# A change to a kernel

A Trainium2 kernel in Tile for eight cores. Each change is traced through the code before it is run; then its result is given, and at the end why.

## The inputs

From the reference program:

~~~python
kernel_name = 'mk_conv_attn_hybrid_d2_conv_nhwc512_r2_d53e91'
~~~

The reference program's inputs, by name, type and shape, before any split over the cores:

~~~text
x: bfloat16 [4, 32, 32, 256]
L0_conv_W_theta: bfloat16 [256, 32]
L0_conv_b_theta: bfloat16 [32]
L0_conv_W_phi: bfloat16 [256, 32]
L0_conv_b_phi: bfloat16 [32]
L0_conv_W_g: bfloat16 [256, 32]
L0_conv_b_g: bfloat16 [32]
L0_conv_W_out: bfloat16 [32, 256]
L0_conv_b_out: bfloat16 [256]
L1_attn_w_qkv: bfloat16 [768, 256]
L1_attn_w_out: bfloat16 [256, 256]
L1_attn_b_out: bfloat16 [256]
L1_ffn_W_gate: bfloat16 [256, 16]
L1_ffn_W1: bfloat16 [16, 256, 512]
L1_ffn_W2: bfloat16 [16, 512, 256]
~~~

## The kernel

This version passes the check below.

~~~python
import numpy as np
from concourse import bass, mybir
from concourse.libnrt import PhysicalAddress, get_dma_mask_from_physical, logical_to_physical_core_id
F16 = mybir.dt.float16
F32 = mybir.dt.float32
BF = mybir.dt.bfloat16
I32 = mybir.dt.int32
U32 = mybir.dt.uint32
AF = mybir.ActivationFunctionType
OP = mybir.AluOpType
AX = mybir.AxisListType
ET = mybir.EngineType
TB = 128
NOVF = 7
SCR = 1152
NCOL = SCR + TB
def input_shard_spec():
    return {"x": (("core_a", "core_b"), None, None, None)}
def _consts():
    c16 = np.zeros((128, 432), np.float16)
    c16[:, 0:128] = np.eye(128)
    c16[:, 128:256] = np.triu(np.ones((128, 128)), 1)
    for p in range(128):
        c16[p, 256 + p // 8] = 0.125
    c16[:, 272:288] = np.arange(16)
    c16[:, 288:296] = np.arange(128)[:, None] + 128 * np.arange(8)[None, :]
    c16[:, 304:432] = 2 * np.eye(128)
    return c16
def _peer(arm, r):
    dst = logical_to_physical_core_id(arm.logical - arm.logical % 8 + r, arm.node_id_4)
    pa = PhysicalAddress.from_phys(dst)
    return {"pid": pa.pnc, "routing_id": pa.rid, "dma_engine_mask": get_dma_mask_from_physical(arm.pa.phys, dst)}
def kernel(tc, ins, outs):
    nc = tc.nc
    T, A, V, G = nc.tensor, nc.scalar, nc.vector, nc.gpsimd
    import ml_dtypes
    c16_d = nc.inline_tensor(_consts(), name="c16_d")
    idb_d = nc.inline_tensor(np.eye(128).astype(ml_dtypes.bfloat16), name="idb_d")
    iota_d = nc.inline_tensor(np.tile(2 * np.arange(1024), (128, 1)).astype(np.float16), name="iota_d")
    o7_d = nc.inline_tensor(np.repeat(np.arange(NOVF), 16)[None, :].astype(np.float32), name="o7_d")
    pid = nc.partition_id([ET.SP])
    hb = pid % 2
    ob = 1 - hb
    with (
        tc.sbuf_pool(name="sb", bufs=1) as sb,
        tc.sbuf_pool(name="wk", bufs=2) as wk,
        tc.psum_pool(name="pu", bufs=2) as pu,
        tc.psum_pool(name="pg", bufs=4) as pg,
    ):
        def unit():
            return pu.tile([128, 2, 512], F32, name="u")
        def gbank(dt=F32):
            return pg.tile([128, 512 if dt == F32 else 1024], dt, name="g", tag="g")
        ones = sb.tile([128, 128], F16, name="ones")
        V.memset(ones[:], 1.0)
        sx = sb.tile([128, 1152], F16, name="sx")
        rx = sb.tile([128, 1152], F16, name="rx")
        Z = sb.tile([128, 4, 32], F16, name="Z")
        Zp = sb.tile([128, 4, 32], F16, name="Zp")
        every = sb.tile([128, 7, 1024], BF, name="every")
        A.preload_act_table_set("natural_log_exp_and_others")
        x_d = ins["x"][0].rearrange("h w c -> (h w) c")
        x = sb.tile([128, 8, 256], BF, name="x", tag="xx")
        idb = sb.tile([128, 128], BF, name="idb")
        nc.gpsimd.dma_start(out=idb[:], in_=idb_d[:, :])
        for i, r0 in enumerate((hb * 512, ob * 512)):
            nc.sync.dma_start(out=x[:, 4 * i:4 * i + 4], in_=x_d[bass.ds(r0, 512)].rearrange("(j p) c -> p j c", p=128))
        wtp = sb.tile([128, 3, 2, 32], BF, name="wtp")
        bcol = sb.tile([128, 2], BF, name="bcol")
        bg = sb.tile([32, 1], BF, name="bg")
        for i, n in enumerate(("theta", "phi", "g")):
            nc.scalar.dma_start(out=wtp[:, i], in_=ins[f"L0_conv_W_{n}"].rearrange("(k p) f -> p k f", p=128))
        for i, n in enumerate(("theta", "phi")):
            nc.scalar.dma_start(out=bcol[:, i:i + 1], in_=ins[f"L0_conv_b_{n}"][None, :, None].to_broadcast([4, 32, 1]))
        c16 = sb.tile([128, 432], F16, name="c16")
        nc.sync.dma_start(out=c16[:], in_=c16_d[:, :])
        idh, tri, avg, io16, sid, id2 = c16[:, 0:128], c16[:, 128:256], c16[:, 256:272], c16[:, 272:288], c16[:, 288:296], c16[:, 304:432]
        wo0 = sb.tile([33, 256], BF, name="wo0")
        nc.sync.dma_start(out=bg[:], in_=ins["L0_conv_b_g"][:, None])
        nc.sync.dma_start(out=wo0[0:32], in_=ins["L0_conv_W_out"][:, :])
        nc.sync.dma_start(out=wo0[32:33], in_=ins["L0_conv_b_out"][None, :])
        wr = sb.tile([128, 5, 256], BF, name="wr")
        for i, r0 in enumerate((hb * 128, ob * 128, 256 + hb * 128, 256 + ob * 128, 512 + hb * 128)):
            nc.sync.dma_start(out=wr[:, i], in_=ins["L1_attn_w_qkv"][bass.ds(r0, 128)])
        wor = sb.tile([128, 2, 2, 128], BF, name="wor")
        for i, r0 in enumerate((hb * 128, ob * 128)):
            nc.sync.dma_start(out=wor[:, :, i], in_=ins["L1_attn_w_out"][:, bass.ds(r0, 128)].rearrange("(k p) c -> p k c", p=128))
        bo1 = sb.tile([1, 256], BF, name="bo1")
        nc.sync.dma_start(out=bo1[:], in_=ins["L1_attn_b_out"][None, :])
        wg = sb.tile([128, 2, 16], BF, name="wg")
        nc.sync.dma_start(out=wg[:], in_=ins["L1_ffn_W_gate"].rearrange("(k p) e -> p k e", p=128))
        iota = sb.tile([128, 1024], F16, name="iota")
        o7 = sb.tile([1, NOVF, 16], F32, name="o7")
        nc.sync.dma_start(out=iota[:], in_=iota_d[:, :])
        nc.sync.dma_start(out=o7[:], in_=o7_d.rearrange("a (i e) -> a i e", e=16))
        W1 = sb.tile([128, 16, 2, 512], BF, name="W1")
        W2 = sb.tile([128, 16, 4, 256], BF, name="W2")
        def load_experts(lo, hi):
            for e in range(lo, hi, 4):
                nc.sync.dma_start(out=W1[:, e:e + 4], in_=ins["L1_ffn_W1"][e:e + 4].rearrange("e (k p) h -> p e k h", p=128))
                nc.sync.dma_start(out=W2[:, e:e + 4], in_=ins["L1_ffn_W2"][e:e + 4].rearrange("e (k p) h -> p e k h", p=128))
        load_experts(0, 8)
        onesb = sb.tile([1, 128], BF, name="onesb")
        G.memset(onesb[:], 1.0)
        epsc = sb.tile([128, 1], F32, name="epsc")
        V.memset(epsc[:], 1e-5)
        V.memset(every[:, 0:4], 0.0)
        G.memset(every[:, 4:7], 0.0)
        with tc.collective(replica_groups=[list(range(8))], shared_outs=[rx[:], Zp[:], every[:]], sems=9) as cc:
            _body(**locals())
def _body(tc, nc, T, A, V, G, cc, outs, sb, wk, unit, gbank, sx, rx, Z, Zp, every, x, idb, wtp, bcol, bg, idh, tri, avg, io16, sid, id2,
          wo0, wr, wor, bo1, wg, iota, o7, W1, W2, ones, onesb, epsc, load_experts, **_):
    s_x, s_z, *s_o = cc.sems
    def warm(n, lhsT=None):
        p = gbank()
        lhsT = ones[:] if lhsT is None else lhsT
        for i in range(n):
            m = T.matmul(p[0:lhsT.shape[-1]], lhsT=lhsT, rhs=ones[:, None, :].to_broadcast([128, 4, 128]), start=True, stop=True)
            tc.keep_in_program_order(m)
    warm(7)
    xT = sb.tile([128, 2, 1024], BF, name="xT", tag="x4")
    for half in range(2):
        p = gbank(BF)
        for k in range(2):
            for j in range(4):
                T.transpose(p[:, (4 * k + j) * 128:(4 * k + j + 1) * 128], x[:, half * 4 + j, k * 128:(k + 1) * 128], idb[:])
        V.tensor_copy(xT[:, 0, half * 512:(half + 1) * 512], p[:, 0:512])
        A.copy(xT[:, 1, half * 512:(half + 1) * 512], p[:, 512:1024])
    wrep = sb.tile([128, 2, 2, 4, 32], BF, name="wrep")
    for i in range(2):
        V.tensor_copy(wrep[:, i], wtp[:, i, :, None, :].to_broadcast([128, 2, 4, 32]))
    bf32 = sb.tile([128, 2], F32, name="bf32")
    V.tensor_copy(bf32[:], bcol[:, 0:2])
    th = sb.tile([128, 512], F16, name="th")
    ph = sb.tile([128, 1024], F16, name="ph")
    for i, half in ((0, 0), (1, 0), (1, 1)):
        p = gbank()
        for k in range(2):
            T.matmul(p[:], lhsT=wrep[:, i, k].rearrange("p r f -> p (r f)"), rhs=xT[:, k, half * 512:half * 512 + 512], start=k == 0, stop=k == 1)
        dst = (th if i == 0 else ph)[:, half * 512:half * 512 + 512]
        if half == 0 and i == 1:
            V.tensor_scalar(dst, p[:], bf32[:, i:i + 1], None, OP.add)
        else:
            A.activation(dst, p[:], AF.Identity, bias=bf32[:, i:i + 1])
    ga = sb.tile([128, 8, 33], F16, name="ga")
    G.memset(ga[:, :, 32:33], 1.0)
    bgl = sb.tile([32, 33], BF, name="bgl")
    wa = sb.tile([33, 257], F16, name="wa")
    def values(_):
        p = gbank()
        for c in range(8):
            for k in range(2):
                T.matmul(p[:, c * 32:c * 32 + 32], lhsT=xT[:, k, c * 128:c * 128 + 128], rhs=wtp[:, 2, k], start=k == 0, stop=k == 1)
        A.copy(ga[:, :, 0:32], p[:, 0:256].rearrange("p (c f) -> p c f", f=32))
        G.memset(bgl[:], 0.0)
        G.tensor_copy(bgl[:, 32:33], bg[:])
        G.memset(wa[0:32, 256:257], 0.0)
        G.memset(wa[32:33, 256:257], 1.0)
        G.tensor_copy(wa[0:32, 0:256], wo0[0:32])
        p = gbank()
        T.matmul(p[0:33, 0:256], lhsT=bgl[:], rhs=wo0[0:32], start=True, stop=True)
        V.tensor_tensor(wa[32:33, 0:256], p[32:33, 0:256], wo0[32:33], OP.add)
    t = sb.tile([128, 4, 256], F32, name="t")
    mv = sb.tile([128, 4, 2], F32, name="mv")
    rstd = sb.tile([128, 4], F32, name="rstd")
    xn = sb.tile([128, 4, 256], F16, name="xn", tag="n2")
    xnT = sx[:, 0:1024].rearrange("p (k n) -> p k n", k=2)
    xlT = sx[:, 1024:1152].rearrange("p (k n) -> p k n", k=2)
    def ln_stats(src, mv, rstd, c):
        st = wk.tile([128, 6], F32, name="st", bufs=4)
        V.bn_stats(st[:], src[:, c])
        V.bn_aggr(mv[:, c], st[:])
        lv = wk.tile([128, 1], F32, name="lv", bufs=4)
        A.activation(lv[:], mv[:, c, 1:2], AF.Ln, bias=epsc[:])
        A.activation(rstd[:, c:c + 1], lv[:], AF.Exp, scale=-0.5)
    def run(order, **stages):
        for w in order.split():
            stages[w[:-1]](int(w[-1]))
    es, ts = {}, {}
    def l0_scores(c):
        u = unit()
        for j in range(2):
            r = 32 * ((2 * c + j) % 4)
            T.matmul(u[:, j], lhsT=th[r:r + 32, c * 128:c * 128 + 128], rhs=ph[r:r + 32, j * 512:j * 512 + 512], start=True, stop=True)
        nm = wk.tile([128, 1], F32, name="nm", bufs=4)
        V.reduce_max(nm[:], u[:], AX.XY, negate=True)
        es[c] = e = wk.tile([128, 8, 128], F16, name="e0", bufs=3)
        A.activation(e[:].rearrange("p m n -> p (m n)"), u[:].rearrange("p j n -> p (j n)"), AF.Exp, bias=nm[:])
    def turn(c):
        p = gbank(F16)
        for m in range(8):
            T.transpose(p[:, m * 128:m * 128 + 128], es[c][:, m], idh)
        ts[c] = eT = wk.tile([128, 8, 128], F16, name="eT", bufs=3)
        return p, eT
    def l0_turn(c):
        p, eT = turn(c)
        if c % 2:
            V.tensor_copy(eT[:].rearrange("p m n -> p (m n)"), p[:])
        else:
            A.copy(eT[:].rearrange("p m n -> p (m n)"), p[:])
    def l0_pv(c):
        es[c] = p = gbank() if c < 2 else unit()[:, 0]
        for m in range(8):
            T.matmul(p[0:33, 0:128], lhsT=ga[:, m], rhs=ts[c][:, m], start=m == 0, stop=m == 7)
        ts[c] = oT = wk.tile([33, 128], F16, name="oT", bufs=3)
        V.tensor_copy(oT[:], p[0:33, 0:128])
    def l0_out(c):
        p, oT = es[c], ts[c]
        T.matmul(p[:, 128:385], lhsT=oT[:], rhs=wa[:], start=True, stop=True)
        rc = wk.tile([128, 1], F32, name="rc")
        V.reciprocal(rc[:], p[:, 384:385])
        V.scalar_tensor_tensor(t[:, c], p[:, 128:384], rc[:], x[:, c], OP.mult, OP.add)
        ln_stats(t, mv, rstd, c)
    def l0_norm(c):
        V.tensor_scalar(xn[:, c], t[:, c], mv[:, c, 0:1], rstd[:, c:c + 1], OP.subtract, OP.mult)
        p = gbank()
        pT = p[:, 0:128].bitcast(F16)
        for k in range(2):
            T.transpose(pT[:, k * 128:k * 128 + 128], xn[:, c, k * 128:k * 128 + 128], idh)
        for k in range(2):
            T.matmul(p[:, 128 + k * 16:144 + k * 16], lhsT=xn[:, c, k * 128:k * 128 + 128], rhs=avg, start=True, stop=True)
        A.copy(xnT[:, :, c * 128:c * 128 + 128], pT.rearrange("p (k n) -> p k n", k=2))
        V.tensor_copy(xlT[:, :, c * 16:c * 16 + 16], p[:, 128:160].rearrange("p (k n) -> p k n", k=2))
    wT = sb.tile([128, 5, 2, 128], BF, name="wT")
    woT = sb.tile([128, 2, 2, 128], BF, name="woT")
    def weights(j):
        p = gbank(BF)
        if j < 2:
            i0, n = ((0, 4), (4, 1))[j]
            for i in range(n):
                for k in range(2):
                    T.transpose(p[:, (i * 2 + k) * 128:(i * 2 + k + 1) * 128], wr[:, i0 + i, k * 128:(k + 1) * 128], idb[:])
            A.copy(wT[:, i0:i0 + n].rearrange("p i k c -> p (i k c)"), p[:, 0:n * 256])
        else:
            for g in range(2):
                for k in range(2):
                    T.transpose(p[:, (g * 2 + k) * 128:(g * 2 + k + 1) * 128], wor[:, k, g], idb[:])
            A.copy(woT[:].rearrange("p i k c -> p (i k c)"), p[:, 0:512])
    run("s0 s1 v0 w0 w1 h6 s2 t0 h1 s3 t1 h1 p0 t2 h1 o0 p1 h1 t3 n0 h1 o1 p2 h2 n1 o2 p3 h2 n2 o3 h5 n3",
        v=values, h=warm, s=l0_scores, t=l0_turn, p=l0_pv, o=l0_out, n=l0_norm, w=weights)
    for arm in tc.SwitchCoreId([ET.Pool], n=128):
        cc.remote_dma(rx[:], sx[:], remote_sem=s_x, **_peer(arm, arm.logical % 8 ^ 1))
    cc.wait_inc(s_x, 16, acquire=[rx[:]])
    after = sb.tile([1, 16], F16, name="after")
    nc.sync.dma_start(out=after[:], in_=rx[0:1, 0:16])
    load_experts(8, 16)
    pxnT = rx[:, 0:1024].rearrange("p (k n) -> p k n", k=2)
    pxlT = rx[:, 1024:1152].rearrange("p (k n) -> p k n", k=2)
    SC = 32 ** -0.5
    q = sb.tile([128, 2, 512], F16, name="q", tag="q2")
    kT = sb.tile([128, 1024], F16, name="kT", tag="k2")
    va = sb.tile([128, 8, 4, 33], F16, name="va")
    G.memset(va[:, :, :, 32:33], 1.0)
    for g in range(2):
        p = gbank()
        for k in range(2):
            T.matmul(p[:], lhsT=wT[:, g, k], rhs=xnT[:, k], start=k == 0, stop=k == 1)
        A.activation(q[:, g], p[:], AF.Copy, scale=SC)
    ql = sb.tile([128, 128], F16, name="ql")
    kl = sb.tile([128, 2, 128], F16, name="kl")
    def landmarks(half):
        lm = (xlT, pxlT)[half]
        p = gbank()
        for i, w in enumerate((0, 2, 3)):
            for k in range(2):
                T.matmul(p[:, i * 64:i * 64 + 64], lhsT=wT[:, w, k], rhs=lm[:, k], start=k == 0, stop=k == 1)
        hs = slice(half * 64, half * 64 + 64)
        A.activation(ql[:, hs], p[:, 0:64], AF.Copy, scale=SC)
        V.tensor_copy(kl[:, 0, hs], p[:, 64:128])
        V.tensor_copy(kl[:, 1, 64 - half * 64:128 - half * 64], p[:, 128:192])
    def keys(half):
        act = (xnT, pxnT)[half]
        p = gbank()
        for k in range(2):
            T.matmul(p[:], lhsT=wT[:, 2, k], rhs=act[:, k], start=k == 0, stop=k == 1)
        A.copy(kT[:, half * 512:half * 512 + 512], p[:])
    def vals(half):
        act = (xnT, pxnT)[half]
        p = gbank()
        for c4 in range(4):
            for k in range(2):
                T.matmul(p[:, c4 * 128:c4 * 128 + 128], lhsT=act[:, k, c4 * 128:c4 * 128 + 128], rhs=wT[:, 4, k], start=k == 0, stop=k == 1)
        V.tensor_copy(va[:, half * 4:half * 4 + 4, :, 0:32], p[:].rearrange("p (c h f) -> p c h f", c=4, h=4))
    NM1 = sb.tile([128, 2, 4, 4, 32], F16, name="NM1")
    G.memset(NM1[:], 0.0)
    nmh = [sb.tile([128, 2, 4, 4], F16, name=f"nmh{i}") for i in range(2)]
    def k1_max(i):
        half, pr = divmod(i, 2)
        u = unit()
        for j in range(2):
            r = 32 * (2 * pr + j)
            for g in range(2):
                o = 64 * (half ^ g)
                for c in range(4):
                    T.matmul(u[:, j, g * 256 + c * 64:g * 256 + c * 64 + 64], lhsT=q[r:r + 32, g, c * 128:c * 128 + 128], rhs=kl[r:r + 32, g, o:o + 64], start=True, stop=True)
        V.reduce_max(nmh[half][:, :, :, 2 * pr:2 * pr + 2].rearrange("p g c h -> p h g c"), u[:].rearrange("p j (g c m) -> p j g c m", g=2, c=4), AX.X, negate=True)
    landmarks(0)
    k1_max(0)
    keys(0)
    k1_max(1)
    vals(0)
    landmarks(1)
    weights(2)
    A2 = sb.tile([128, 4, 128], F16, name="A2")
    AT2 = sb.tile([128, 4, 128], F16, name="AT2")
    ic = sb.tile([128, 4], F32, name="ic")
    nic = sb.tile([128, 4], F32, name="nic")
    E2 = sb.tile([128, 4, 128], F32, name="E2")
    s2 = sb.tile([128, 4], F32, name="s2")
    k2p = [gbank() for _ in range(4)]
    nm2 = sb.tile([128, 4], F32, name="nm2")
    for h in range(4):
        r = 32 * h
        T.matmul(k2p[h][:, 0:128], lhsT=ql[r:r + 32], rhs=kl[r:r + 32, 0], start=True, stop=True)
    for h in range(4):
        V.reduce_max(nm2[:, h:h + 1], k2p[h][:, 0:128], AX.X, negate=True)
        A.activation(E2[:, h], k2p[h][:, 0:128], AF.Exp, bias=nm2[:, h:h + 1], accum_out=s2[:, h:h + 1])
    keys(1)
    vals(1)
    S = []
    def a2(_):
        r2 = sb.tile([128, 4], F32, name="r2")
        V.reciprocal(r2[:], s2[:])
        V.tensor_tensor(A2[:], E2[:], r2[:, :, None].to_broadcast([128, 4, 128]), OP.mult)
        p = gbank(F16)
        for h in range(4):
            T.transpose(p[:, h * 128:h * 128 + 128], A2[:, h], idh)
        A.copy(AT2[:], p[:, 0:512].rearrange("p (h c) -> p h c", h=4))
        p = gbank()
        T.matmul(p[:], lhsT=ones[:], rhs=A2[:].rearrange("p h c -> p (h c)"), start=True, stop=True)
        n1 = sb.tile([128, 4], F32, name="n1")
        V.reduce_max(n1[:], p[:].rearrange("p (h c) -> p h c", h=4), AX.X)
        V.reciprocal(ic[:], n1[:])
        V.tensor_scalar(nic[:], ic[:], -1.0, None, OP.mult)
    def s_step(i):
        p = gbank()
        a = S[-1] if i else AT2
        if i:
            T.matmul(p[:], lhsT=id2, rhs=a[:].rearrange("p h c -> p (h c)"), start=True, stop=False)
        for h in range(4):
            T.matmul(p[:, h * 128:h * 128 + 128], lhsT=a[:, h], rhs=a[:, h], start=i == 0, stop=h == 3 or i == 0)
        Sn = sb.tile([128, 4, 128], F16, name=f"S{i}", tag=f"S{i % 3}")
        pv = p[:].rearrange("p (h c) -> p h c", h=4)
        if i:
            A.copy(Sn[:], pv)
        else:
            V.tensor_tensor(Sn[:], pv, nic[:, :, None].to_broadcast([128, 4, 128]), OP.mult)
        S.append(Sn)
    Wc = sb.tile([128, 4, 32], F16, name="Wc0")
    def k3_scores(h):
        u = unit()
        r = 32 * h
        for j in range(2):
            T.matmul(u[:, j], lhsT=ql[r:r + 32], rhs=kT[r:r + 32, j * 512:j * 512 + 512], start=True, stop=True)
        nm = wk.tile([128, 1], F32, name="nm", bufs=4)
        V.reduce_max(nm[:], u[:], AX.XY, negate=True)
        es[h] = e = wk.tile([128, 8, 128], F16, name="e0", bufs=3)
        A.activation(e[:].rearrange("p m n -> p (m n)"), u[:].rearrange("p j n -> p (j n)"), AF.Exp, bias=nm[:])
    def k3_turn(h):
        p, eT = turn(h)
        if h % 2:
            V.tensor_copy(eT[:].rearrange("p m n -> p (m n)"), p[:])
        else:
            A.copy(eT[:].rearrange("p m n -> p (m n)"), p[:])
    def k3_v(h):
        p = gbank()
        for c in range(8):
            T.matmul(p[:, 0:33], lhsT=ts[h][:, c], rhs=va[:, c, h], start=c == 0, stop=c == 7)
        r3 = wk.tile([128, 1], F32, name="r3")
        V.reciprocal(r3[:], p[:, 32:33])
        V.tensor_scalar(Wc[:, h], p[:, 0:32], r3[:], None, OP.mult)
    B = [A2]
    def b_step(i):
        p = gbank()
        b = B[-1]
        T.matmul(p[:], lhsT=id2, rhs=b[:].rearrange("p h c -> p (h c)"), start=True, stop=False)
        for h in range(4):
            T.matmul(p[:, h * 128:h * 128 + 128], lhsT=S[i][:, h], rhs=b[:, h], start=False, stop=h == 3)
        Bn = sb.tile([128, 4, 128], F16, name=f"B{i}", tag=f"B{i % 2}")
        pv = p[:].rearrange("p (h c) -> p h c", h=4)
        if i % 2:
            A.copy(Bn[:], pv)
        else:
            V.tensor_copy(Bn[:], pv)
        B.append(Bn)
    def z_out(_):
        p = gbank()
        for h in range(4):
            T.matmul(p[:, h * 32:h * 32 + 32], lhsT=B[6][:, h], rhs=Wc[:, h], start=True, stop=True)
        V.tensor_tensor(Z[:], p[:, 0:128].rearrange("p (h c) -> p h c", h=4), ic[:, :, None].to_broadcast([128, 4, 32]), OP.mult)
    e1 = sb.tile([128, 2, 4, 512], F16, name="e1", tag="p8")
    nmT1 = sb.tile([128, 2, 512], F16, name="nmT1")
    rs = sb.tile([128, 2, 512], F32, name="rs", tag="x4")
    def k1_nm(g):
        V.tensor_tensor(NM1[:, g, :, :, 0], nmh[0][:, g], nmh[1][:, g], OP.min)
        p = gbank(F16)
        for c in range(4):
            T.transpose(p[:, c * 128:c * 128 + 128], NM1[:, g, c].rearrange("p h f -> p (h f)"), idh)
        A.copy(nmT1[:, g], p[:, 0:512])
    def k1_exp(i):
        g, pr = divmod(i, 2)
        u = unit()
        for j in range(2):
            r = 32 * (2 * pr + j)
            T.matmul(u[:, j], lhsT=ones[r:r + 32, :], rhs=nmT1[r:r + 32, g], start=True, stop=False)
            T.matmul(u[:, j], lhsT=kl[r:r + 32, g], rhs=q[r:r + 32, g], start=False, stop=True)
        A.activation(e1[:, g, 2 * pr:2 * pr + 2], u[:], AF.Exp)
    def k1_sum(g):
        p = gbank()
        for h in range(4):
            T.matmul(p[32 * h:32 * h + 32], lhsT=ones[:, 0:32], rhs=e1[:, g, h], start=True, stop=True)
        ls = wk.tile([128, 512], F32, name="ls", bufs=1)
        A.activation(ls[:], p[:], AF.Ln)
        A.activation(rs[:, g], ls[:], AF.Exp, scale=-1.0)
    run("h3 a0 c0 c1 h3 s0 c2 t0 b0 s1 c3 t1 b1 s2 v0 t2 b2 v1 s3 t3 v2 b3 s4 v3 b4 s5 m2 b5 z0 "
        "h1 m3 h1 n0 h1 n1 e0 e1 d0 e2 e3 d1",
        h=warm,
        c=k3_scores, a=a2, s=s_step, t=k3_turn, v=k3_v, b=b_step, z=z_out, m=k1_max, n=k1_nm, e=k1_exp, d=k1_sum)
    for arm in tc.SwitchCoreId([ET.Pool], n=128):
        cc.remote_dma(Zp[:], Z[:], remote_sem=s_z, **_peer(arm, arm.logical % 8 ^ 1))
    cc.wait_inc(s_z, 16, acquire=[Zp[:]])
    aT = sb.tile([128, 2, 512], F16, name="aT")
    def k1_z(g):
        p = gbank()
        for h in range(4):
            T.matmul(p[32 * h:32 * h + 32], lhsT=(Z, Zp)[g][:, h], rhs=e1[:, g, h], start=True, stop=True)
        V.tensor_tensor(aT[:, g], p[:], rs[:, g], OP.mult)
    run("z0 z1", z=k1_z)
    t2 = sb.tile([128, 4, 256], F32, name="t2")
    mv2 = sb.tile([128, 4, 2], F32, name="mv2")
    rstd2 = sb.tile([128, 4], F32, name="rstd2")
    xn2 = sb.tile([128, 4, 256], F16, name="xn2", tag="n2")
    xn2T = sb.tile([128, 2, 512], F16, name="xn2T", tag="k2")
    lg = sb.tile([128, 4, 16], F32, name="lgt")
    m8 = sb.tile([128, 4, 8], F32, name="m8")
    i8 = sb.tile([128, 4, 8], U32, name="i8")
    def l1_out(c):
        p = gbank()
        T.matmul(p[:, 0:256], lhsT=onesb[:], rhs=bo1[:], start=True, stop=False)
        for g in range(2):
            T.matmul(p[:, 0:256], lhsT=aT[:, g, c * 128:c * 128 + 128], rhs=woT[:, g].rearrange("p k c -> p (k c)"), start=False, stop=g == 1)
        V.tensor_tensor(t2[:, c], p[:, 0:256], t[:, c], OP.add)
        ln_stats(t2, mv2, rstd2, c)
    def l1_norm(c):
        V.tensor_scalar(xn2[:, c], t2[:, c], mv2[:, c, 0:1], rstd2[:, c:c + 1], OP.subtract, OP.mult)
        p = gbank()
        pT = p[:, 0:128].bitcast(F16)
        for k in range(2):
            T.transpose(pT[:, k * 128:k * 128 + 128], xn2[:, c, k * 128:k * 128 + 128], idh)
        A.copy(xn2T[:, :, c * 128:c * 128 + 128], pT.rearrange("p (k n) -> p k n", k=2))
        ts[c] = p
    def l1_logits(c):
        p = ts[c]
        for k in range(2):
            T.matmul(p[:, 128:144], lhsT=xn2T[:, k, c * 128:c * 128 + 128], rhs=wg[:, k], start=k == 0, stop=k == 1)
        A.copy(lg[:, c], p[:, 128:144])
        V.max(m8[:, c], lg[:, c])
        V.max_index(i8[:, c], m8[:, c], lg[:, c])
    run("o0 o1 n0 o2 n1 g0 o3 n2 g1 n3 g2 g3", o=l1_out, n=l1_norm, g=l1_logits)
    idxf = sb.tile([128, 4, 2], F16, name="idxf")
    V.tensor_copy(idxf[:], i8[:, :, 0:2])
    oh = sb.tile([128, 2, 4, 16], F16, name="oh")
    for kk in range(2):
        V.tensor_tensor(oh[:, kk], io16[:, None, :].to_broadcast([128, 4, 16]), idxf[:, :, kk:kk + 1].to_broadcast([128, 4, 16]), OP.is_equal)
    M = sb.tile([128, 4, 16], F16, name="M")
    V.tensor_tensor(M[:], oh[:, 0], oh[:, 1], OP.add)
    dl = sb.tile([128, 4, 16], F32, name="dl")
    V.tensor_tensor(dl[:], lg[:], m8[:, :, 0:1].to_broadcast([128, 4, 16]), OP.subtract)
    ex = sb.tile([128, 4, 16], F32, name="ex")
    A.activation(ex[:], dl[:], AF.Exp)
    gl = sb.tile([1, 1], F32, name="gl")
    A.activation(gl[:], ex[0:1, 0, 0:1], AF.Gelu)
    p = gbank()
    for c in range(4):
        T.matmul(p[:, 64:80], lhsT=ones[:], rhs=M[:, c], start=c == 0, stop=c == 3)
    for c in range(4):
        for c2 in range(c):
            T.matmul(p[:, c * 16:c * 16 + 16], lhsT=ones[:], rhs=M[:, c2], start=c2 == 0, stop=False)
        T.matmul(p[:, c * 16:c * 16 + 16], lhsT=tri, rhs=M[:, c], start=c == 0, stop=True)
    cnt = sb.tile([128, 17], F32, name="cnt")
    V.memset(cnt[:, 0:1], 0.0)
    V.tensor_copy(cnt[:, 1:17], p[:, 64:80])
    inc_ = sb.tile([128, 17], F32, name="incl")
    V.tensor_tensor_scan(inc_[:], cnt[:], cnt[:], 0.0, OP.add, OP.bypass)
    off = inc_[:, 0:16]
    base = sb.tile([128, 4, 16], F32, name="base")
    V.tensor_tensor(base[:], p[:, 0:64].rearrange("p (c e) -> p c e", c=4), off[:, None, :].to_broadcast([128, 4, 16]), OP.add)
    tmp = sb.tile([128, 2, 4, 16], F32, name="tmp")
    V.tensor_tensor(tmp[:], base[:, None].to_broadcast([128, 2, 4, 16]), oh[:], OP.mult)
    pos = sb.tile([128, 2, 4], F32, name="pos")
    V.reduce_sum(pos[:], tmp[:], AX.X)
    psn = sb.tile([128, 4], F32, name="psn")
    V.scalar_tensor_tensor(psn[:], pos[:, 0], -1.0, pos[:, 1], OP.mult, OP.subtract)
    pdf = sb.tile([128, 4], F32, name="pdf")
    V.tensor_tensor(pdf[:], pos[:, 0], pos[:, 1], OP.subtract)
    V.scalar_tensor_tensor(pdf[:], pdf[:], -1.0, pdf[:], OP.mult, OP.max)
    V.tensor_scalar(pos[:], pos[:], 2.0, None, OP.mult)
    rint = sb.tile([1, 17 + 2 * NOVF], I32, name="rint")
    V.tensor_copy(rint[:, 0:16], off[0:1])
    P = sb.tile([128, 4, 1024], F16, name="P", tag="p8")
    for c in range(4):
        pa = wk.tile([128, 1024], F16, name="pa", tag="e0", bufs=3)
        if c % 2:
            A.activation(pa[:], iota[:], AF.Abs, bias=psn[:, c:c + 1])
            V.tensor_scalar(P[:, c], pa[:], pdf[:, c:c + 1], None, OP.is_equal)
        else:
            V.tensor_scalar(P[:, c], iota[:], pos[:, 0, c:c + 1], None, OP.is_equal)
            V.tensor_scalar(pa[:], iota[:], pos[:, 1, c:c + 1], None, OP.is_equal)
            V.tensor_tensor(P[:, c], P[:, c], pa[:], OP.add)
    xs = sb.tile([128, 2, NCOL], F16, name="xs")
    ys = sb.tile([128, 2, NCOL], F16, name="ys")
    G.memset(xs[:, :, 1024:NCOL], 0.0)
    us = [unit(), unit()]
    warm(12, M[:, 0])
    for c in range(4):
        for half in range(2):
            for k in range(2):
                T.matmul(us[half][:, k], lhsT=xn2[:, c, k * 128:k * 128 + 128], rhs=P[:, c, half * 512:half * 512 + 512], start=c == 0, stop=c == 3)
    for half in range(2):
        A.copy(xs[:, 0, half * 512:half * 512 + 512], us[half][:, 0])
        V.tensor_copy(xs[:, 1, half * 512:half * 512 + 512], us[half][:, 1])
    sm = sb.tile([128, 4], F32, name="sm")
    V.reduce_sum(sm[:], ex[:], AX.X)
    V.reciprocal(sm[:], sm[:])
    V.tensor_tensor(ex[:], ex[:], M[:], OP.mult)
    Gt = sb.tile([128, 4, 16], F16, name="Gt")
    V.tensor_tensor(Gt[:], ex[:], sm[:, :, None].to_broadcast([128, 4, 16]), OP.mult)
    B8 = [128, 8, 16]
    Es = sb.tile(B8, F32, name="Es")
    El = sb.tile(B8, F32, name="El")
    V.tensor_tensor(Es[:], sid[:, :, None].to_broadcast(B8), off[:, None, :].to_broadcast(B8), OP.is_ge)
    V.tensor_tensor(El[:], sid[:, :, None].to_broadcast(B8), inc_[:, None, 1:17].to_broadcast(B8), OP.is_ge)
    G.tensor_tensor(Es[:], Es[:], El[:], OP.subtract)
    c1 = cnt[0:1, 1:17]
    ov = sb.tile([1, 16], F32, name="ov")
    ov2 = sb.tile([1, 16], F32, name="ov2")
    G.tensor_scalar(ov[:], c1, 128.5, None, OP.is_gt)
    for th_ in (256.5, 384.5):
        G.tensor_scalar(ov2[:], c1, th_, None, OP.is_gt)
        G.tensor_tensor(ov[:], ov[:], ov2[:], OP.add)
    oi = sb.tile([1, 16], F32, name="oi")
    V.tensor_tensor_scan(oi[:], ov[:], ov[:], 0.0, OP.add, OP.bypass)
    ox = sb.tile([1, 16], F32, name="ox")
    G.tensor_tensor(ox[:], oi[:], ov[:], OP.subtract)
    B7 = [1, NOVF, 16]
    ge = sb.tile(B7, F32, name="ge")
    V.tensor_tensor(ge[:], o7[:], ox[:, None, :].to_broadcast(B7), OP.is_ge)
    lt = sb.tile(B7, F32, name="lt")
    V.tensor_tensor(lt[:], o7[:], oi[:, None, :].to_broadcast(B7), OP.is_lt)
    sel = sb.tile(B7, F32, name="sel")
    G.tensor_tensor(sel[:], ge[:], lt[:], OP.mult)
    sA = sb.tile(B7, F32, name="sA")
    G.tensor_tensor(sA[:], o7[:], ox[:, None, :].to_broadcast(B7), OP.subtract)
    G.tensor_scalar(sA[:], sA[:], 128.0, 128.0, OP.mult, OP.add)
    cm = sb.tile([1, 16], F32, name="cm")
    G.tensor_scalar(cm[:], c1, -128.0, None, OP.add)
    V.tensor_tensor(sA[:], sA[:], cm[:, None, :].to_broadcast(B7), OP.min)
    G.tensor_tensor(sA[:], sA[:], off[0:1, None, :].to_broadcast(B7), OP.add)
    G.tensor_tensor(sA[:], sA[:], sel[:], OP.mult)
    se = sb.tile(B7, F32, name="se")
    G.tensor_tensor(se[:], sel[:], io16[0:1, None, :].to_broadcast(B7), OP.mult)
    ri = sb.tile([1, 1 + 2 * NOVF], F32, name="ri")
    V.tensor_copy(ri[:, 0:1], oi[:, 15:16])
    V.reduce_sum(ri[:, 1:1 + NOVF], sA[:], AX.X)
    V.reduce_sum(ri[:, 1 + NOVF:], se[:], AX.X)
    V.tensor_copy(rint[:, 16:], ri[:])
    def vload(ap, **kw):
        return nc.values_load_multi_w_load_instructions(ap, skip_runtime_bounds_check_because="offsets are sums of counts that add to 1024", **kw)[1]
    PT = sb.tile([128, 8, 512], F16, name="PT")
    gs = sb.tile([128, 8], F32, name="gs")
    W1s = [sb.tile([128, 2, 512], BF, name=f"W1s{i}") for i in range(2)]
    W2s = [sb.tile([128, 4, 256], BF, name=f"W2s{i}") for i in range(2)]
    def fetch(i):
        V.tensor_copy(W1s[i % 2][:], W1[:, bass.ds(exq[i], 1)].rearrange("p a k h -> p (a k) h"))
        V.tensor_copy(W2s[i % 2][:], W2[:, bass.ds(exq[i], 1)].rearrange("p a k h -> p (a k) h"))
    hov = [sb.tile([128, 4, TB], F16, name=f"hov{i}") for i in range(2)]
    def ffn1(w, o, h=None):
        u = gbank()
        for hc in range(4):
            for k in range(2):
                T.matmul(u[:, hc * 128:hc * 128 + 128], lhsT=w[:, k, hc * 128:hc * 128 + 128], rhs=xs[:, k, bass.ds(o, TB)], start=k == 0, stop=k == 1)
        h = h or wk.tile([128, 4, TB], F16, name="h")
        A.activation(h[:], u[:].rearrange("p (c n) -> p c n", c=4), AF.Gelu)
        return h
    def ffn2(w, o, h):
        y = gbank()
        for dc in range(2):
            for k in range(4):
                T.matmul(y[:, dc * 128:dc * 128 + 128], lhsT=w[:, k, dc * 128:dc * 128 + 128], rhs=h[:, k], start=k == 0, stop=k == 3)
        V.tensor_copy(ys[:, :, bass.ds(o, TB)], y[:, 0:256].rearrange("p (k n) -> p k n", k=2))
    offp = vload(rint[0:1, 0:16], engines=[ET.PE, ET.DVE], min_val=0, max_val=1024)
    (nov,) = vload(rint[0:1, 16:17], min_val=0, max_val=NOVF)
    stp = vload(rint[0:1, 17:17 + NOVF], engines=[ET.PE, ET.DVE], min_val=0, max_val=1024)
    exq = vload(rint[0:1, 17 + NOVF:], engines=[ET.DVE], min_val=0, max_val=15)
    hs = {}
    for e in range(16):
        hs[e] = ffn1(W1[:, e], offp[e])
        if e:
            ffn2(W2[:, e - 1], offp[e - 1], hs.pop(e - 1))
        if 1 <= e <= 4:
            c = e - 1
            p = unit()[:].rearrange("p a b -> p (a b)").bitcast(F16)[:, 0:1024]
            for s in range(8):
                T.transpose(p[:, s * 128:s * 128 + 128], P[:, c, s * 128:s * 128 + 128], idh)
            V.tensor_copy(PT[:, :, c * 128:c * 128 + 128], p.rearrange("p (s t) -> p s t", s=8))
        elif e == 5:
            u = unit()[:, 0]
            for s in range(8):
                for c in range(4):
                    T.matmul(u[:, s * 16:s * 16 + 16], lhsT=P[:, c, s * 128:s * 128 + 128], rhs=Gt[:, c], start=c == 0, stop=c == 3)
            V.tensor_tensor(Es[:], Es[:], u[:, 0:128].rearrange("p (s e) -> p s e", s=8), OP.mult)
            V.reduce_sum(gs[:], Es[:], AX.X)
        elif e in (9, 11):
            fetch((e - 9) // 2)
    def overflow(i, w2, o, h):
        if i == NOVF:
            ffn2(w2, o, h)
            return
        with tc.If(nov > i) as c:
            if i >= 2:
                fetch(i)
            h2 = ffn1(W1s[i % 2], stp[i], hov[i % 2])
            ffn2(w2, o, h)
            overflow(i + 1, W2s[i % 2], stp[i], h2)
        with c.Else():
            ffn2(w2, o, h)
    overflow(0, W2[:, 15], offp[15], hs.pop(15))
    ysl = sb.tile([128, 8, 256], F16, name="ysl", tag="xx")
    for s4 in range(2):
        p = gbank(F16)
        for i in range(4):
            s = 4 * s4 + i
            for k in range(2):
                T.transpose(p[:, (2 * i + k) * 128:(2 * i + k + 1) * 128], ys[:, k, s * 128:s * 128 + 128], idh)
            if s % 2:
                A.activation(ysl[:, s], p[:, i * 256:i * 256 + 256], AF.Copy, scale=gs[:, s:s + 1])
            else:
                V.tensor_scalar(ysl[:, s], p[:, i * 256:i * 256 + 256], gs[:, s:s + 1], None, OP.mult)
    oc = sb.tile([128, 1024], BF, name="oc", tag="q2")
    acc = [unit(), unit()]
    for s in range(6):
        for c in range(4):
            T.matmul(acc[c // 2][:, c % 2, 0:256], lhsT=PT[:, s, c * 128:c * 128 + 128], rhs=ysl[:, s], start=s == 0, stop=False)
    o_d = outs[0].rearrange("b h w c -> (b h w) c").rearrange("(r j p) c -> p r j c", p=128, j=4)
    for c in range(4):
        p = acc[c // 2][:, c % 2, 0:256]
        for s in (6, 7):
            T.matmul(p, lhsT=PT[:, s, c * 128:c * 128 + 128], rhs=ysl[:, s], start=False, stop=s == 7)
        V.tensor_tensor(oc[:, c * 256:c * 256 + 256], p, t2[:, c], OP.add)
    for arm in tc.SwitchCoreId([ET.Pool], n=512):
        r = arm.logical % 8
        if r:
            cc.remote_dma(every[:, r - 1], oc[:], remote_sem=s_o[r - 1], **_peer(arm, 0))
        else:
            for k in range(7):
                cc.wait_inc(s_o[k], 16 if k < 3 else 8, acquire=[every[:, k]])
    for r, eng in ((0, nc.sync), (1, nc.sync), (2, nc.scalar), (3, nc.sync), (4, nc.scalar), (5, nc.sync), (6, nc.scalar), (7, nc.sync)):
        src = every[:, r - 1] if r else oc[:]
        eng.dma_start(out=o_d[:, r], in_=src.rearrange("p (j c) -> p j c", j=4))
~~~

## The check

Each version is built for the chip and then run in the instruction-level simulator with its race detector on. The run must end, and the outputs must be finite and agree with the reference within bounds. A version can fail by a data race, a semaphore race, a deadlock, NaN or inf, wrong values, a read of memory that it has not written, or a refusal by the build. The simulator fills memory that was never written with NaN and refuses most reads of bytes that still belong to an earlier tile. Tile gives a tile its slot at its first write; tiles of one tag take their slots in the order in which the code first writes them, while other ready work may be reordered; a deadlock over slots is found when the kernel is built.

## Change 1, to the kernel above

~~~diff
--- before.py
+++ after.py
@@ -236,7 +236,7 @@
                 for k in range(2):
                     T.transpose(p[:, (g * 2 + k) * 128:(g * 2 + k + 1) * 128], wor[:, k, g], idb[:])
             A.copy(woT[:].rearrange("p i k c -> p (i k c)"), p[:, 0:512])
-    run("s0 s1 v0 w0 w1 h6 s2 t0 h1 s3 t1 h1 p0 t2 h1 o0 p1 h1 t3 n0 h1 o1 p2 h2 n1 o2 p3 h2 n2 o3 h5 n3",
+    run("s0 s1 v0 w0 w1 h6 s2 t0 h1 s3 t1 h1 p0 t2 h1 o0 p1 h1 t3 n0 h1 o1 p2 h2 n1 o2 p3 h2 n2 o3 h4 n3",
         v=values, h=warm, s=l0_scores, t=l0_turn, p=l0_pv, o=l0_out, n=l0_norm, w=weights)
     for arm in tc.SwitchCoreId([ET.Pool], n=128):
         cc.remote_dma(rx[:], sx[:], remote_sem=s_x, **_peer(arm, arm.logical % 8 ^ 1))
@@ -246,11 +246,15 @@
     load_experts(8, 16)
     pxnT = rx[:, 0:1024].rearrange("p (k n) -> p k n", k=2)
     pxlT = rx[:, 1024:1152].rearrange("p (k n) -> p k n", k=2)
+    class _InOrder:
+        def __getattr__(self, name):
+            return lambda *a, **k: tc.keep_in_program_order(getattr(V, name)(*a, **k))
+    VP = _InOrder()
     SC = 32 ** -0.5
     q = sb.tile([128, 2, 512], F16, name="q", tag="q2")
     kT = sb.tile([128, 1024], F16, name="kT", tag="k2")
     va = sb.tile([128, 8, 4, 33], F16, name="va")
-    G.memset(va[:, :, :, 32:33], 1.0)
+    G.memset(va[:, :, :, 32:33], -1.0)
     for g in range(2):
         p = gbank()
         for k in range(2):
@@ -266,8 +270,8 @@
                 T.matmul(p[:, i * 64:i * 64 + 64], lhsT=wT[:, w, k], rhs=lm[:, k], start=k == 0, stop=k == 1)
         hs = slice(half * 64, half * 64 + 64)
         A.activation(ql[:, hs], p[:, 0:64], AF.Copy, scale=SC)
-        V.tensor_copy(kl[:, 0, hs], p[:, 64:128])
-        V.tensor_copy(kl[:, 1, 64 - half * 64:128 - half * 64], p[:, 128:192])
+        A.copy(kl[:, 0, hs], p[:, 64:128])
+        A.copy(kl[:, 1, 64 - half * 64:128 - half * 64], p[:, 128:192])
     def keys(half):
         act = (xnT, pxnT)[half]
         p = gbank()
@@ -280,7 +284,7 @@
         for c4 in range(4):
             for k in range(2):
                 T.matmul(p[:, c4 * 128:c4 * 128 + 128], lhsT=act[:, k, c4 * 128:c4 * 128 + 128], rhs=wT[:, 4, k], start=k == 0, stop=k == 1)
-        V.tensor_copy(va[:, half * 4:half * 4 + 4, :, 0:32], p[:].rearrange("p (c h f) -> p c h f", c=4, h=4))
+        VP.tensor_copy(va[:, half * 4:half * 4 + 4, :, 0:32], p[:].rearrange("p (c h f) -> p c h f", c=4, h=4))
     NM1 = sb.tile([128, 2, 4, 4, 32], F16, name="NM1")
     G.memset(NM1[:], 0.0)
     nmh = [sb.tile([128, 2, 4, 4], F16, name=f"nmh{i}") for i in range(2)]
@@ -293,17 +297,15 @@
                 o = 64 * (half ^ g)
                 for c in range(4):
                     T.matmul(u[:, j, g * 256 + c * 64:g * 256 + c * 64 + 64], lhsT=q[r:r + 32, g, c * 128:c * 128 + 128], rhs=kl[r:r + 32, g, o:o + 64], start=True, stop=True)
-        V.reduce_max(nmh[half][:, :, :, 2 * pr:2 * pr + 2].rearrange("p g c h -> p h g c"), u[:].rearrange("p j (g c m) -> p j g c m", g=2, c=4), AX.X, negate=True)
+        VP.reduce_max(nmh[half][:, :, :, 2 * pr:2 * pr + 2].rearrange("p g c h -> p h g c"), u[:].rearrange("p j (g c m) -> p j g c m", g=2, c=4), AX.X, negate=True)
     landmarks(0)
     k1_max(0)
     keys(0)
-    k1_max(1)
     vals(0)
+    warm(2)
     landmarks(1)
-    weights(2)
     A2 = sb.tile([128, 4, 128], F16, name="A2")
     AT2 = sb.tile([128, 4, 128], F16, name="AT2")
-    ic = sb.tile([128, 4], F32, name="ic")
     nic = sb.tile([128, 4], F32, name="nic")
     E2 = sb.tile([128, 4, 128], F32, name="E2")
     s2 = sb.tile([128, 4], F32, name="s2")
@@ -313,25 +315,25 @@
         r = 32 * h
         T.matmul(k2p[h][:, 0:128], lhsT=ql[r:r + 32], rhs=kl[r:r + 32, 0], start=True, stop=True)
     for h in range(4):
-        V.reduce_max(nm2[:, h:h + 1], k2p[h][:, 0:128], AX.X, negate=True)
+        VP.reduce_max(nm2[:, h:h + 1], k2p[h][:, 0:128], AX.X, negate=True)
         A.activation(E2[:, h], k2p[h][:, 0:128], AF.Exp, bias=nm2[:, h:h + 1], accum_out=s2[:, h:h + 1])
     keys(1)
-    vals(1)
+    k1_max(1)
     S = []
     def a2(_):
         r2 = sb.tile([128, 4], F32, name="r2")
-        V.reciprocal(r2[:], s2[:])
-        V.tensor_tensor(A2[:], E2[:], r2[:, :, None].to_broadcast([128, 4, 128]), OP.mult)
+        VP.reciprocal(r2[:], s2[:])
+        VP.tensor_tensor(A2[:], E2[:], r2[:, :, None].to_broadcast([128, 4, 128]), OP.mult)
         p = gbank(F16)
         for h in range(4):
             T.transpose(p[:, h * 128:h * 128 + 128], A2[:, h], idh)
         A.copy(AT2[:], p[:, 0:512].rearrange("p (h c) -> p h c", h=4))
-        p = gbank()
+        es["n1"] = p = gbank()
         T.matmul(p[:], lhsT=ones[:], rhs=A2[:].rearrange("p h c -> p (h c)"), start=True, stop=True)
+    def n1_max(_):
         n1 = sb.tile([128, 4], F32, name="n1")
-        V.reduce_max(n1[:], p[:].rearrange("p (h c) -> p h c", h=4), AX.X)
-        V.reciprocal(ic[:], n1[:])
-        V.tensor_scalar(nic[:], ic[:], -1.0, None, OP.mult)
+        VP.reduce_max(n1[:], es["n1"][:].rearrange("p (h c) -> p h c", h=4), AX.X, negate=True)
+        VP.reciprocal(nic[:], n1[:])
     def s_step(i):
         p = gbank()
         a = S[-1] if i else AT2
@@ -344,7 +346,8 @@
         if i:
             A.copy(Sn[:], pv)
         else:
-            V.tensor_tensor(Sn[:], pv, nic[:, :, None].to_broadcast([128, 4, 128]), OP.mult)
+            n1_max(0)
+            VP.tensor_tensor(Sn[:], pv, nic[:, :, None].to_broadcast([128, 4, 128]), OP.mult)
         S.append(Sn)
     Wc = sb.tile([128, 4, 32], F16, name="Wc0")
     def k3_scores(h):
@@ -353,13 +356,13 @@
         for j in range(2):
             T.matmul(u[:, j], lhsT=ql[r:r + 32], rhs=kT[r:r + 32, j * 512:j * 512 + 512], start=True, stop=True)
         nm = wk.tile([128, 1], F32, name="nm", bufs=4)
-        V.reduce_max(nm[:], u[:], AX.XY, negate=True)
+        VP.reduce_max(nm[:], u[:], AX.XY, negate=True)
         es[h] = e = wk.tile([128, 8, 128], F16, name="e0", bufs=3)
         A.activation(e[:].rearrange("p m n -> p (m n)"), u[:].rearrange("p j n -> p (j n)"), AF.Exp, bias=nm[:])
     def k3_turn(h):
         p, eT = turn(h)
         if h % 2:
-            V.tensor_copy(eT[:].rearrange("p m n -> p (m n)"), p[:])
+            VP.tensor_copy(eT[:].rearrange("p m n -> p (m n)"), p[:])
         else:
             A.copy(eT[:].rearrange("p m n -> p (m n)"), p[:])
     def k3_v(h):
@@ -367,8 +370,8 @@
         for c in range(8):
             T.matmul(p[:, 0:33], lhsT=ts[h][:, c], rhs=va[:, c, h], start=c == 0, stop=c == 7)
         r3 = wk.tile([128, 1], F32, name="r3")
-        V.reciprocal(r3[:], p[:, 32:33])
-        V.tensor_scalar(Wc[:, h], p[:, 0:32], r3[:], None, OP.mult)
+        VP.reciprocal(r3[:], p[:, 32:33])
+        VP.tensor_scalar(Wc[:, h], p[:, 0:32], r3[:], None, OP.mult)
     B = [A2]
     def b_step(i):
         p = gbank()
@@ -381,18 +384,18 @@
         if i % 2:
             A.copy(Bn[:], pv)
         else:
-            V.tensor_copy(Bn[:], pv)
+            VP.tensor_copy(Bn[:], pv)
         B.append(Bn)
     def z_out(_):
         p = gbank()
         for h in range(4):
             T.matmul(p[:, h * 32:h * 32 + 32], lhsT=B[6][:, h], rhs=Wc[:, h], start=True, stop=True)
-        V.tensor_tensor(Z[:], p[:, 0:128].rearrange("p (h c) -> p h c", h=4), ic[:, :, None].to_broadcast([128, 4, 32]), OP.mult)
+        VP.tensor_tensor(Z[:], p[:, 0:128].rearrange("p (h c) -> p h c", h=4), nic[:, :, None].to_broadcast([128, 4, 32]), OP.mult)
     e1 = sb.tile([128, 2, 4, 512], F16, name="e1", tag="p8")
     nmT1 = sb.tile([128, 2, 512], F16, name="nmT1")
     rs = sb.tile([128, 2, 512], F32, name="rs", tag="x4")
     def k1_nm(g):
-        V.tensor_tensor(NM1[:, g, :, :, 0], nmh[0][:, g], nmh[1][:, g], OP.min)
+        VP.tensor_tensor(NM1[:, g, :, :, 0], nmh[0][:, g], nmh[1][:, g], OP.min)
         p = gbank(F16)
         for c in range(4):
             T.transpose(p[:, c * 128:c * 128 + 128], NM1[:, g, c].rearrange("p h f -> p (h f)"), idh)
@@ -412,8 +415,9 @@
         ls = wk.tile([128, 512], F32, name="ls", bufs=1)
         A.activation(ls[:], p[:], AF.Ln)
         A.activation(rs[:, g], ls[:], AF.Exp, scale=-1.0)
-    run("h3 a0 c0 c1 h3 s0 c2 t0 b0 s1 c3 t1 b1 s2 v0 t2 b2 v1 s3 t3 v2 b3 s4 v3 b4 s5 m2 b5 z0 "
-        "h1 m3 h1 n0 h1 n1 e0 e1 d0 e2 e3 d1",
+    run("h3 a0 x1 c0 s0 h2 c1 s1 t0 c2 b0 s2 t1 c3 b1 s3 v0 m2 t2 b2 v1 s4 m3 t3 v2 b3 n0 s5 b4 e0 n1 v3 b5 z0 "
+        "e1 d0 w2 e2 e3 d1",
+        x=vals, w=weights,
         h=warm,
         c=k3_scores, a=a2, s=s_step, t=k3_turn, v=k3_v, b=b_step, z=z_out, m=k1_max, n=k1_nm, e=k1_exp, d=k1_sum)
     for arm in tc.SwitchCoreId([ET.Pool], n=128):
~~~

### Trace

1. The diff, hunk by hunk.
 - First `run` string: `h5` becomes `h4` before `n3`, one warm matmul fewer on its `g` bank.
 - New class `_InOrder` and `VP`: Vector calls wrapped in `tc.keep_in_program_order`.
 - `va[..., 32:33]` is set to -1.0 instead of 1.0.
 - `landmarks`: the two `kl` copies move from Vector to Scalar.
 - `vals`, `k1_max`, the k2 maxima, `a2`, `s_step`, `k3_*`, `b_step`, `z_out`, `k1_nm`: V becomes VP.
 - `k1_max(1)` moves after `keys(1)`; `warm(2)` is added; `weights(2)` and `vals(1)` move into the second `run`.
 - `ic` is removed; `n1_max` splits from `a2`, negates, writes `nic`, and is called from `s_step(0)` through `es["n1"]`.
 - `z_out` multiplies by `nic`.
 - The second `run` string is reordered, with `x=vals`, `w=weights`.

2. `h4`: `warm(4)` writes a `gbank()` with start=True each time and nothing reads it. No dependence hangs on the count.

3. `_InOrder`. Does the class body resolve `tc` and `V`? `__getattr__` is a function nested in `_body`, so both are closure variables of `_body`, and both are parameters. `getattr(V, name)(*a, **k)` issues the instruction and passes its result on, as `m = T.matmul(...)` followed by `tc.keep_in_program_order(m)` does in `warm`. The builder's handling of a Vector instruction there is not printed. The wrapped names, `tensor_copy`, `reduce_max`, `reciprocal`, `tensor_tensor` and `tensor_scalar`, are all existing Vector calls, and none of their return values is used.

4. Signs. With column 32 of `va` at -1, `k3_v` gives p[:,32] = -sum(e), so `r3` = -1/sum and `Wc` is the negated normalised product. The sum holds exp(0) terms at each row maximum, so it is at least about 1 in magnitude: no division by zero. `va[:, c, h]` has no other reader. `n1_max` with `negate=True` gives -max of the column sums, and `reciprocal` gives `nic` = -1/max, the same value as the old `-1.0 * ic`. S0 = (A2ᵀ-type product)·`nic` is unchanged. Z = (B6ᵀ Wc)·`nic` = (-)(-) = positive, equal to the old `ic` product. Do any old readers of `ic` remain? The former ones were `a2` and `z_out`, and both are rewritten.

5. `kl` on Scalar. `A.copy(kl[:, 0, hs], p[:, 64:128])` reads fp32 PSUM and writes fp16 SBUF; Scalar may do both, and `A.copy(kT...)` has the same form. For half=1 the second slice is kl[:,1,0:64], and for half=0 it is 64:128, as before. Bank p is now read by Scalar alone.

6. `k1_max(1)` after `keys(1)`. It has half=0, pr=1, reads q, kl[:,0,0:64] for g=0 and kl[:,1,64:128] for g=1. Both were written by `landmarks(0)`. It fills nmh[0] heads 2,3; heads 0,1 came from `k1_max(0)`. `k1_nm(0)` reads nmh[0] and nmh[1], the latter from m2 (heads 0,1) and m3 (heads 2,3). The string has m2, then m3, then n0, so all four blocks are written first.

7. `vals(1)` as x1. `k3_v(0)` reads va[:, 0..7, 0]. x1 stands before v0, so chunks 4..7 are written. `run` calls `stages["x"](1)`, which is `vals(1)`. It reads `pxnT`, whose rx was acquired earlier and receives no second transfer. `w2` calls `weights(2)`, writing `woT` before `l1_out`, its first reader.

8. `es["n1"]` and the four `g` slots. The `k2p` tiles take all four at once; each is released by its Vector max and its Scalar exp, with no other open bank needed by them. After `h3`: a0 takes T (transposes) and N (column sums); x1 takes one; s0 takes one. That is N plus two further tiles, with T already consumed by `A.copy(AT2...)`. Then `n1_max(0)` reads N and frees it, before `h2` asks for a slot. Would kept order make a circle? Vector order is x1's copy, c0's max, n1's max, n1's reciprocal, S0's multiply. Each waits only on work written earlier in the text: x1's matmuls need a slot that earlier tiles give up, and s0's bank does not need N's release. No later instruction feeds an earlier one.

9. The second run by hand: scores c0 s0 c1 s1 t0 c2. `e0` has three slots: c0, c1, c2 fill them and c3 needs t0's transposes, which precede it. `eT` has three: t0, t1, t2 fill them, and t3 follows v0. `ts[h]` is set by `turn(h)` before v(h) each time: t0/v0, t1/v1, t2/v2, t3/v3. `nm` has four slots, one per score step. Units rotate over two slots through c, m and e, each drained by its own stage's max or exp.

10. S and B chains. Steps run s0 s1 b0 s2 b1 s3 b2 s4 b3 s5 b4 b5. S3 reuses S0's slot: its readers s1 and b0 precede s3. S4 reuses S1's: s2 and b1 precede. S5 reuses S2's: s3 and b2 precede s5. B2 reuses B0's slot, whose reader b1 precedes it, and the last, B5 over B3, follows b4. `S[i]` in b_step(i) always exists: b5 follows s5. B[6] exists at z0 after b5, and all four Wc heads are written by then since v3 stands before b5.

11. e and d. e0 reads nmT1[:,0] after n0; e2 and e3 read nmT1[:,1] after n1; d0 follows e0 and e1; d1 follows e2 and e3. `rs` (tag x4) first overwrites xT at d0, and xT's last reader was in the first run. Z is written at z0 and sent after the run; nothing writes Z later, so the send reads stable bytes. Zp's wait and `acquire` are untouched.

12. PSUM rules. Each two-engine bank use (p of k2p by Vector then Scalar; N by Vector only) is ordered by tile dependences within a tensor. The Trainium skill's PSUM page limits a Vector instruction to one PSUM tensor input: `VP.tensor_tensor(Sn, pv, nic)` has pv in PSUM and nic in SBUF, and z_out likewise. `E2`, `r2`, `nmh` lie in SBUF. All operands of the changed multi-input Vector instructions start at partition 0, so no quadrant mismatch arises there. The space lost to `ic` only shrinks the total.

13. Weighing. No fault was traced. The riskiest new access is the late read of `es["n1"]`, held across x1 and s0 with Vector order fixed; `n1_max(0)` placed before the `Sn` multiply and before `h2` closes it with four slots. The paired negations close on `nic` in `z_out`. The remaining doubt is the unseen treatment of kept order on Vector. The forecast is that it will pass.

Verdict before the run: it passes the check (chance of passing: 87 in 100).

### Result

The version passed the check.

## Why change 1 passed

A near version read memory that it had not written, or went out of bounds:

~~~text
concourse.bass_interp.WorkerFailure: Worker process crashed during simulation: 7 (exit code 1), 8 (exit code 1)
Worker 7 raised RuntimeError: Attempt to read data for sbuf tensor nic_695 (id: 82) accessed memory that's uninitialized
(The other workers' errors are in this exception's `raised`, and on stderr.)
~~~

From that version to this one:

~~~diff
--- before.py
+++ after.py
@@ -347,4 +347,5 @@
             A.copy(Sn[:], pv)
         else:
+            n1_max(0)
             VP.tensor_tensor(Sn[:], pv, nic[:, :, None].to_broadcast([128, 4, 128]), OP.mult)
         S.append(Sn)
@@ -415,7 +416,7 @@
         A.activation(ls[:], p[:], AF.Ln)
         A.activation(rs[:, g], ls[:], AF.Exp, scale=-1.0)
-    run("h3 a0 x1 c0 s0 y0 h2 c1 s1 t0 c2 b0 s2 t1 c3 b1 s3 v0 m2 t2 b2 v1 s4 m3 t3 v2 b3 n0 s5 b4 e0 n1 v3 b5 z0 "
+    run("h3 a0 x1 c0 s0 h2 c1 s1 t0 c2 b0 s2 t1 c3 b1 s3 v0 m2 t2 b2 v1 s4 m3 t3 v2 b3 n0 s5 b4 e0 n1 v3 b5 z0 "
         "e1 d0 w2 e2 e3 d1",
-        x=vals, y=n1_max, w=weights,
+        x=vals, w=weights,
         h=warm,
         c=k3_scores, a=a2, s=s_step, t=k3_turn, v=k3_v, b=b_step, z=z_out, m=k1_max, n=k1_nm, e=k1_exp, d=k1_sum)
~~~

The version holds because every new early read has its writer ahead of it in the code. The likeliest break was `nic`. The change takes the maximum and reciprocal out of `a2` into `n1_max`, so stage `a0` no longer writes `nic`, while `s_step(0)` still reads it in `VP.tensor_tensor(Sn[:], pv, nic[...]...)`. The line `n1_max(0)`, just ahead of that multiply, supplies it, reading the bank that `a2` left in `es["n1"]`.

In the near version that line is absent and `y0`, the stage `n1_max`, follows `s0` in the `run` string, so the multiply on `nic` is issued before any write of it. The message says exactly this: a read of "sbuf tensor nic_695" that is "uninitialized". The deciding rule, that memory never written may not be read, comes from the check and the message; that a read depends only on the writes ahead of it in the code is borne out by this run, since `y0` would have written `nic` later and the read still found it unwritten.

The sign change is also consistent: `Wc` is negated by the -1.0 column, `nic` is -1/max, and their product in `z_out` restores Z.

On a chip. No chip run of this version is shown, and a pass in the simulator leaves that open.

The trace in hindsight. Steps 4 and 8 decided it: `nic` keeps its old value and `n1_max(0)` precedes the `Sn` multiply. Recounts agree: tags `S{i % 3}` and `B{i % 2}`, three `e0` and `eT` slots, four `g` slots, and kl halves 0:64 and 64:128. Step 3 left the builder's treatment of `keep_in_program_order` on Vector open, and step 8 argued that no slot circle forms; the pass bears out both for this build.

To carry over. When a computation is split out of one staged function into another, find in the new stage order the first read of each value it produces and confirm that the new call stands before it.
